# A change to a kernel

A Trainium2 kernel in raw Bass. Each change is traced through the code before it is run; then its result is given, and at the end why.

## The inputs

From the reference program:

~~~python
kernel_name = 'mk_perceiver_d1_seqx_r4_1c950a'
~~~

The reference program's inputs, by name, type and shape:

~~~text
x: float32 [64, 64, 256]
ctx_1024: float32 [64, 256, 256]
L0_xattn_Wq: float32 [256, 256]
L0_xattn_bq: float32 [256]
L0_xattn_Wkv: float32 [512, 256]
L0_xattn_bkv: float32 [512]
L0_xattn_q_gamma: float32 [16]
L0_xattn_q_beta: float32 [16]
L0_xattn_k_gamma: float32 [16]
L0_xattn_k_beta: float32 [16]
L0_xattn_Wproj: float32 [256, 256]
L0_xattn_bproj: float32 [256]
L0_attn_Wq: float32 [256, 256]
L0_attn_bq: float32 [256]
L0_attn_Wk: float32 [256, 256]
L0_attn_bk: float32 [256]
L0_attn_Wv: float32 [256, 256]
L0_attn_bv: float32 [256]
L0_attn_Wo: float32 [256, 256]
L0_attn_bo: float32 [256]
L0_attn_J_attn: float32 [16, 16, 16]
L0_attn_lambda_attn: float32 []
L0_ffn_router_w: float32 [256, 16]
L0_ffn_gate_w: float32 [16, 256, 128]
L0_ffn_up_w: float32 [16, 256, 128]
L0_ffn_down_w: float32 [16, 128, 256]
L0_ffn_shared_gate_w: float32 [256, 256]
L0_ffn_shared_up_w: float32 [256, 256]
L0_ffn_shared_down_w: float32 [256, 256]
~~~

## The kernel

This version passes the check below. Parts that the changes do not touch are left out, as marked.

~~~python
from contextlib import ExitStack
import numpy as np
import concourse.bass as bass
from concourse import mybir
ALU = mybir.AluOpType
ACT = mybir.ActivationFunctionType
AX = mybir.AxisListType
F32 = mybir.dt.float32
BF16 = mybir.dt.bfloat16
F32R = mybir.dt.float32r
I32 = mybir.dt.int32
U32 = mybir.dt.uint32
P = 128
DIM = 256
H, HD = 16, 16
B, N, M = 64, 64, 256
TOK = B * N
TILES = TOK // P
KD = DIM // P
HG = P // HD
G = H // HG
QG = 4
HP = H // 2
E, F = 16, 128
PAIRS = 2 * TOK
SLOTS = PAIRS // P + E
DEEP = 4
EPS = 1e-5
MASKED = -1e30
MAGIC = 1597463007.0
C_XT, C_Q = 1, 2
C_K, C_V = (0, 3), (4, 5)
C_USES, C_BANKS = 6, 2
A_QT, A_KT = 0, (1, 2)
A_MAX = 3
A_S = 11
A_OT = 19
A_USES, A_BANKS = 20, 2
B_XT, B_QK, B_V, B_QJ = 0, 1, 2, 3
B_S, B_PT, B_O = (4, 5), (6, 7), (8, 9)
B_WO, B_HT, B_GU, B_ST, B_Y = 10, 11, 12, 13, 14
B_USES, B_BANKS = 15, 3
class Event:
    def __init__(self, sem, k=1, per=1):
        self.sem, self.k, self.per = sem, k, per
    def of(self, tile):
        return tile * self.per + self.k
def freed(eng, event, tile, buffers=1):
    if not isinstance(tile, int) or tile >= buffers:
        eng.wait_ge(event.sem, tile * event.per + (event.k - buffers * event.per))
def ahead(eng, event, j, lag):
    if not isinstance(j, int) or j >= lag:
        eng.wait_ge(event.sem, event.of(j - lag))
def column(t, j):
    return t[:, j:j + 1] if isinstance(j, int) else t[:, bass.ds(j, 1)]
def row(t, j):
    return t[:, j, :] if isinstance(j, int) else t[:, bass.ds(j, 1), :].rearrange("p o m -> p (o m)")
def block_of(t, j):
    return t[j] if isinstance(j, int) else t[bass.ds(j, 1), :, :].rearrange("o p m -> p (o m)")
def perceiver_block(nc, w, out):
    x, ctxT = w["x"], w["ctxT"]
    with ExitStack() as ctx:
        def sb(name, shape, dt=F32):
            return ctx.enter_context(nc.sbuf_tensor(name, shape, dt))
        def sem(name):
            return ctx.enter_context(nc.semaphore(name))
# ... lines 67 to 70 left out
        wa = {n: sb("wa_" + n, [P, KD, DIM]) for n in "qkvo"}
        jmix = sb("jmix", [P, QG, P])
        w_route = sb("w_route", [P, KD, E])
        ws_gu = sb("ws_gu", [P, KD, 2 * DIM])
        ws_down = sb("ws_down", [P, KD, DIM])
        cols = sb("cols", [P, 15])
# ... lines 77 to 83 left out
        before = sb("before", [P, P])
# ... lines 85 to 125 left out
        x1T = sb("x1T", [P, KD, P])
# ... lines 127 to 178 left out
        rows_d = nc.dram_tensor("normalised_rows", (TOK, DIM), F32, kind="Internal").ap()
        base_d = nc.dram_tensor("rows_without_experts", (TOK, DIM), F32, kind="Internal").ap()
        y_d = nc.dram_tensor("expert_rows", (SLOTS * P, DIM), F32, kind="Internal").ap()
        ringC = ctx.enter_context(nc.psum_tensor("ringC", [P, C_BANKS, 512], F32))
        ringA = ctx.enter_context(nc.psum_tensor("ringA", [P, A_BANKS, 512], F32))
        oA = ctx.enter_context(nc.psum_tensor("oA", [P, 512], F32))
        ringB = ctx.enter_context(nc.psum_tensor("ringB", [P, B_BANKS, 512], F32))
        def bankA(u):
            return ringA[:, u % A_BANKS, :]
        def bankC(u):
            return ringC[:, u % C_BANKS, :]
        def bankB(u):
            return ringB[:, u % B_BANKS, :]
        def ring(name, banks, uses):
            full = [sem(f"full{name}{k}") for k in range(banks)]
            free = [sem(f"free{name}{k}") for k in range(banks)]
            return ([Event(full[u % banks], u // banks + 1, uses // banks) for u in range(uses)],
                    [Event(free[u % banks], u // banks + 1, uses // banks) for u in range(uses)])
        fullC, freeC = ring("C", C_BANKS, C_USES)
        fullA, freeA = ring("A", A_BANKS, A_USES)
        fullB, freeB = ring("B", B_BANKS, B_USES)
        def claim(pe, free, banks, u, tile):
            if u >= banks:
                pe.wait_ge(free[u - banks].sem, free[u - banks].of(tile))
            else:
                freed(pe, free[u + len(free) - banks], tile)
        def claimA(pe, u, tile):
            claim(pe, freeA, A_BANKS, u, tile)
        def claimC(pe, u, tile):
            claim(pe, freeC, C_BANKS, u, tile)
        def claimB(pe, u, tile):
            claim(pe, freeB, B_BANKS, u, tile)
        x1_ready, x2_ready, su_ready, qkT_ready = freeA[A_OT], freeB[B_WO], freeB[B_GU], freeB[B_QK]
# ... lines 212 to 227 left out
        out_done = [sem(f"out_done{c}") for c in range(DEEP)]
        ctx_in = [sem(f"ctx_in{k}") for k in range(KD)]
        def chain(name, *steps):
            one = sem(name)
            return {n: Event(one, k + 1, len(steps)) for k, n in enumerate(steps)}
        ev = {}
        for ln in "abc":
            ev.update(chain(f"{ln}_norm", f"{ln}_stats", f"{ln}_meanvar", f"{ln}_veps"))
            ev.update(chain(f"{ln}_rstd", f"{ln}_rstd"))
        ev.update(chain("newton", "s_eps", "s_shift", "newton_y0", *(f"newton_{s}" for n in range(3)
                        for s in (f"t{n}", f"u{n}", f"y{n + 1}"))))
        ev.update(chain("k_sq", "k_sq01", "k_sq23"))
        ev.update(chain("k_sum", "k_sum01", "k_sum23"))
        ev.update(chain("kn_ready", "kn01_ready", "kn23_ready"))
        ev.update(chain("qbdb_ready", "qbdb0_ready", "qbdb1_ready"))
        ev.update(chain("qbd_ready", "qbd0_ready", "qbd1_ready"))
        ev.update(chain("shift_ready", "shift0_ready", "shift1_ready"))
        ev.update(chain("pv", "pv0", "pv1", "pv2", "pv3"))
        ev.update(chain("heads_out", "rz0", "onlo0", "on0_ready", "rz1", "onlo1", "on1_ready"))
        ev.update(chain("z2", "z2_ready", "rz2_ready"))
        for n in ("ct_ready ct_rest_ready xn_ready xres_ready q_sq q_sum qn_ready x1n_ready x1b_ready q4_ready"
                  " oT_ready proj_full hT_ready route_full mx2_ready sh_ready ex_ready pn_ready h_ready th_ready sg_ready").split():
            ev.update(chain(n, n))
        for n in ("hot_ready hot_used ids_copied rows_turned rowsT_ready gu_ready eth_ready esg_ready esu_ready"
                  " esu_turned esuT_ready y_summed y_ready pos_copied half_summed res_ready").split():
            ev.update(chain(n, n))
        def bank(k):
            return ringC[:, k, :] if k < 2 else ringA[:, k - 2, :] if k < 4 else oA[:, :] if k == 4 else ringB[:, k - 5, :]
        block = ctx.enter_context(nc.Block())
        def rounds(eng, count, body, drain=0):
            for c in range(DEEP):
                body(c, c, 0)
            with eng.Fori(1, count // DEEP) as n:
                for c in range(DEEP):
                    body(n * DEEP + c, c, n)
            for c in range(drain):
                body(count + c, c, count // DEEP)
        def tiles(eng, step):
            for e in range(5):
                step(*(e - lag if e >= lag else None for lag in range(5)), (e - 1) % 2)
            with eng.Fori(2, TILES // 2 - 1) as n:
                for odd in range(2):
                    step(*(n * 2 + (odd + 1 - lag) for lag in range(5)), odd)
            for e in range(TILES - 1, TILES + 4):
                step(*(e - lag if e - lag < TILES else None for lag in range(5)), (e - 1) % 2)
# ... lines 273 to 275 left out
        def _(sp):
            def load(dst, src, done=weights_in):
                sp.dma_start(dst, src).then_inc(done, 16)
            def halves(name):
                return w[name].rearrange("(k p) n -> p k n", p=P)
            def load_cross_weights():
                load(cols[:, :], w["cols"])
                load(rows[:, :, :], w["rows"].partition_broadcast(P))
                load(wx_kv_in, halves("wx_kv"))
                load(wx_q[:, :, :], halves("wx_q"))
                load(wx_o[:, :, :], w["wx_o"])
                load(wa["o"][:, :, :], halves("wa_o"))
                load(ident[:, :], w["ident"])
                load(headmask[:, :], w["headmask"])
            def load_self_weights():
                for dst, name in ((wa["q"], "wa_q"), (wa["k"], "wa_k"), (wa["v"], "wa_v"), (w_route, "w_route"),
                                  (ws_down, "ws_down")):
                    load(dst[:, :, :], halves(name), self_weights_in)
                load(ws_gu[:, :, 0:DIM], halves("ws_gate"), self_weights_in)
                load(ws_gu[:, :, DIM:2 * DIM], halves("ws_up"), self_weights_in)
                load(jmix[:, :, :], w["jmix"], self_weights_in)
                load(quadmask[:, :], w["quadmask"], self_weights_in)
                load(causal[:, :], w["causal"], self_weights_in)
            def load_expert_weights():
                load(before[:, :], w["before"], expert_weights_in)
                load(numbers[:, :], w["numbers"].partition_broadcast(P), expert_weights_in)
                load(lane_no[:, :], w["lane_no"], expert_weights_in)
                load(w_down[:, :, :], w["e_down"].rearrange("e f d -> f e d"), expert_weights_in)
                for k in range(KD):
                    for half, name in enumerate(("e_gate", "e_up")):
                        load(w_gu[:, k, :, half * F:(half + 1) * F], w[name][:, k * P:(k + 1) * P, :].rearrange("e p f -> p e f"),
                             expert_weights_in)
            def load_tile(c):
                freed(sp, ev["ct_rest_ready"], c)
                for k in range(KD):
                    here = ctx_d[c, k] if isinstance(c, int) else \
                        ctx_d[bass.ds(c, 1), k, :, :, :].rearrange("o p b m -> p (o b) m")
                    sp.dma_start(ct_in[:, k, :, :], here).then_inc(ctx_in[k], 16)
                freed(sp, ev["xn_ready"], c)
                freed(sp, ev["xres_ready"], c)
                sp.dma_start(xt[:, :], block_of(x_d, c)).then_inc(x_in, 16)
            def step(e, c, a, b, d, s):
                if e is not None:
                    load_tile(e)
                if isinstance(e, int) and e == 0:
                    load_self_weights()
                if isinstance(e, int) and e == 2:
                    load_expert_weights()
                if d is not None:
                    sp.wait_ge(ev["h_ready"].sem, ev["h_ready"].of(d))
                    sp.dma_start(block_of(rows_t, d), h[:, :]).then_inc(h_out, 16)
                    sp.wait_ge(freeB[B_Y].sem, freeB[B_Y].of(d))
                    sp.dma_start(block_of(base_t, d), base[:, :]).then_inc(base_out, 16)
            rows_t = rows_d.rearrange("(t p) d -> t p d", p=P)
# ... lines 330 to 334 left out
            def store_y(j, c, n):
                sp.wait_ge(ev["y_ready"].sem, ev["y_ready"].of(j))
                sp.dma_start(block_of(y_t, j), y[:, c, :]).then_inc(y_out[c], 16)
            rounds(sp, SLOTS, store_y)
            def store_out(t, c, n):
                ahead(sp, ev["half_summed"], t, DEEP)
                sp.dma_start(base4[:, c, :], block_of(base_t, t)).then_inc(base_in[c], 16)
                if not isinstance(t, int) or t >= 2:
                    store_last(t - 2, (c - 2) % DEEP, n)
            def store_last(t, c, n):
                sp.wait_ge(ev["res_ready"].sem, ev["res_ready"].of(t))
                sp.dma_start(block_of(out_t, t), res[:, c, :]).then_inc(out_done[c], 16)
# ... lines 347 to 353 left out
        def _(pe):
# ... lines 355 to 360 left out
            def context_product(c, s, u, jj, part, halves=(0, 1)):
                if 0 in halves:
                    claimC(pe, u, c)
                if u == C_K[0] and 0 in halves:
                    pe.wait_ge(ev["ct_rest_ready"].sem, ev["ct_rest_ready"].of(c))
                for half in halves:
                    j = 2 * jj + half
# ... lines 368 to 373 left out
                if 1 in halves:
                    mm.then_inc(fullC[u].sem, 1)
            def turn(claim_, u, bank, full, src, tile):
                claim_(pe, u, tile)
                for k in range(KD):
                    mm = pe.transpose(bank(u)[:, k * P:(k + 1) * P], src[:, k * P:(k + 1) * P], ident[:, :])
                mm.then_inc(full[u].sem, 1)
            def project(claim_, u, bank, full, lhs, rhs, tile, n=DIM):
                claim_(pe, u, tile)
                for k in range(KD):
                    mm = pe.matmul(bank(u)[:, 0:n], lhs(k), rhs[:, k, 0:n], start=(k == 0), stop=(k == 1))
                mm.then_inc(full[u].sem, 1)
            def keys_turned(a, g):
                claimA(pe, A_KT[g], a)
                if g == 0:
                    pe.wait_ge(ev["kn23_ready"].sem, ev["kn23_ready"].of(a))
                for j in range(4):
                    mm = pe.transpose(bankA(A_KT[g])[:, j * P:(j + 1) * P], kn[:, j, g * P:(g + 1) * P], ident[:, :])
                mm.then_inc(fullA[A_KT[g]].sem, 1)
            def rough_scores(a, rounds_):
                for r in rounds_:
                    b, g, half = r // 4, r // 2 % 2, r % 2
                    u = A_MAX + r
                    claimA(pe, u, a)
                    if r == 0:
                        pe.wait_ge(freeA[A_KT[1]].sem, freeA[A_KT[1]].of(a))
                    if r in (0, 2):
                        pe.wait_ge(ev[f"qbdb{g}_ready"].sem, ev[f"qbdb{g}_ready"].of(a))
                    for c in range(2):
                        hh = 4 * half + 2 * c
                        mm = pe.matmul(bankA(u)[:, c * M:(c + 1) * M], qbdb[:, g, b, hh:hh + 2, :].rearrange("p a n -> p (a n)"),
                                       kTb[:, g, b * M:(b + 1) * M], start=True, stop=True)
                    mm.then_inc(fullA[u].sem, 1)
            def scores(a, r):
                b, g, mc = r // 4, r // 2 % 2, r % 2
                u = A_S + r
                claimA(pe, u, a)
                pe.matmul(bankA(u), kT[:, g, b * M + mc * P:b * M + (mc + 1) * P],
                          qbd[:, g, b, :, :].rearrange("p a n -> p (a n)"), start=True, stop=False)
                pe.wait_ge(ev[f"shift{b}_ready"].sem, ev[f"shift{b}_ready"].of(a))
                pe.matmul(bankA(u), negones[:, :], shift[:, b, 4 * g:4 * g + 4, :].rearrange("p a n -> p (a n)"),
                          start=False, stop=True).then_inc(fullA[u].sem, 1)
            def weighted(a, q):
                b, g = q // 2, q % 2
                pe.wait_ge(freeA[A_S + 2 * q + 1].sem, freeA[A_S + 2 * q + 1].of(a))
                if q == 0:
                    freed(pe, ev["on1_ready"], a)
                if q == 2:
                    pe.wait_ge(ev["on0_ready"].sem, ev["on0_ready"].of(a))
                for p4 in range(4):
                    hp = 4 * g + p4
                    for mc in range(2):
                        mm = pe.matmul(oA[:, hp * 34:hp * 34 + 33], pt[:, q % 2, mc, p4 * P:(p4 + 1) * P],
                                       va[:, 2 * b + mc, hp, 0:33], start=(mc == 0), stop=(mc == 1))
                mm.then_inc(ev[f"pv{q}"].sem, 1)
            def heads_turned(a):
                claimA(pe, A_OT, a)
                for b in range(2):
                    pe.wait_ge(ev[f"on{b}_ready"].sem, ev[f"on{b}_ready"].of(a))
                    mm = pe.transpose(bankA(A_OT)[:, b * P:(b + 1) * P], on[:, b, :, :].rearrange("p a d -> p (a d)"), ident[:, :])
                mm.then_inc(fullA[A_OT].sem, 1)
            def self_qk(b):
                if isinstance(b, int) and b == 0:
                    pe.wait_ge(self_weights_in, 16 * 10)
                claimB(pe, B_QK, b)
                pe.wait_ge(freeB[B_XT].sem, freeB[B_XT].of(b))
                for s, wt in enumerate((wa["q"], wa["k"])):
                    for g in range(G):
                        at = (s * G + g) * P
                        for k in range(KD):
                            mm = pe.matmul(bankB(B_QK)[:, at:at + P], wt[:, k, g * P:(g + 1) * P], x1T[:, k, :],
                                           start=(k == 0), stop=(k == 1))
                mm.then_inc(fullB[B_QK].sem, 1)
            def self_mix(b):
                if isinstance(b, int) and b == 0:
                    pe.wait_ge(self_weights_set, 1)
                claimB(pe, B_QJ, b)
                pe.wait_ge(ev["q4_ready"].sem, ev["q4_ready"].of(b))
                for q4 in range(QG):
                    mm = pe.matmul(bankB(B_QJ)[:, q4 * P:(q4 + 1) * P], jmix[:, q4, :], qk4[:, 0, q4, :], start=True, stop=True)
                mm.then_inc(fullB[B_QJ].sem, 1)
            def self_scores(b, g):
                claimB(pe, B_S[g], b)
                pe.wait_ge(bdt_ready.sem, bdt_ready.of(b))
                pe.wait_ge(qkT_ready.sem, qkT_ready.of(b))
                for p4 in range(4):
                    q4, j = 2 * g + p4 // 2, p4 % 2
                    for bb in range(2):
                        at = (p4 * 2 + bb) * N
                        mm = pe.matmul(bankB(B_S[g])[:, at:at + N],
                                       bd[:, q4, bb, 2 * j:2 * j + 2, :].rearrange("p a n -> p (a n)"),
                                       qk4[:, 1, q4, bb * N:(bb + 1) * N], start=True, stop=True)
                mm.then_inc(fullB[B_S[g]].sem, 1)
            def probs_turned(b, g):
                claimB(pe, B_PT[g], b)
                pe.wait_ge(ev["pn_ready"].sem, ev["pn_ready"].of(b))
                for p4 in range(4):
                    hp = 4 * g + p4
                    mm = pe.transpose(bankB(B_PT[g])[:, p4 * P:(p4 + 1) * P],
                                      pn[:, 2 * hp:2 * hp + 2, :].rearrange("p a n -> p (a n)"), ident[:, :])
                mm.then_inc(fullB[B_PT[g]].sem, 1)
            def self_weighted(b, bb):
                claimB(pe, B_O[bb], b)
                if bb == 0:
                    pe.wait_ge(freeB[B_V].sem, freeB[B_V].of(b))
                    pe.wait_ge(freeB[B_PT[1]].sem, freeB[B_PT[1]].of(b))
                pe.matmul(bankB(B_O[bb])[0:32, 0:HD], v2[:, 0, 0, :], v2[:, 0, 0, 0:HD], start=True, stop=True)
                lo = bb * N
                for g in range(G):
                    for odd in range(2):
                        for p4 in range(4):
                            hp = 4 * g + p4
                            mm = pe.matmul(bankB(B_O[bb])[32 * p4:32 * p4 + 32, g * N:(g + 1) * N],
                                           v2[lo:lo + N, hp, odd, :], pT[lo:lo + N, hp, odd * N:(odd + 1) * N],
                                           start=(odd == 0), stop=(odd == 1))
                mm.then_inc(fullB[B_O[bb]].sem, 1)
            def step(e, c, a, b, d, s):
                if c is not None:
                    context_product(c, s, C_K[0], 0, 0, (0,))
                if d is not None:
                    pe.wait_ge(su_ready.sem, su_ready.of(d))
                    turn(claimB, B_ST, bankB, fullB, su, d)
                if c is not None:
                    context_product(c, s, C_K[0], 0, 0, (1,))
                if d is not None:
                    pe.wait_ge(freeB[B_ST].sem, freeB[B_ST].of(d))
                    project(claimB, B_Y, bankB, fullB, lambda k: suT[:, k, :], ws_down, d)
                if b is not None:
                    pe.wait_ge(ev["x1n_ready"].sem, ev["x1n_ready"].of(b))
                    turn(claimB, B_XT, bankB, fullB, x1n, b)
                if a is not None:
                    rough_scores(a, (0, 1))
                if b is not None:
                    self_qk(b)
                if c is not None:
                    pe.wait_ge(ev["xn_ready"].sem, ev["xn_ready"].of(c))
                    turn(claimC, C_XT, bankC, fullC, xn, c)
                if a is not None:
                    rough_scores(a, (2, 3))
                if b is not None:
                    project(claimB, B_V, bankB, fullB, lambda k: x1T[:, k, :], wa["v"], b)
                if a is not None:
                    rough_scores(a, (4,))
                if c is not None:
                    pe.wait_ge(freeC[C_XT].sem, freeC[C_XT].of(c))
                    project(claimC, C_Q, bankC, fullC, lambda k: xnT[:, k, :], wx_q, c)
                if a is not None:
                    rough_scores(a, (5,))
                    rough_scores(a, (6, 7))
                if b is not None:
                    self_mix(b)
                if a is not None:
                    for r in range(4):
                        scores(a, r)
                    weighted(a, 0)
                if b is not None:
                    self_scores(b, 0)
                    self_scores(b, 1)
                if a is not None:
                    weighted(a, 1)
                    scores(a, 4)
                    scores(a, 5)
                if c is not None:
                    context_product(c, s, C_K[1], 1, 0)
                if a is not None:
# ... lines 539 to 553 left out
                if b is not None:
                    pe.wait_ge(o2T_ready.sem, o2T_ready.of(b))
                    project(claimB, B_WO, bankB, fullB, lambda k: o2T[:, k, :, :].rearrange("p a n -> p (a n)"), wa["o"], b)
                if c is not None:
                    context_product(c, s, C_V[1], 1, 1)
# ... lines 559 to 564 left out
                if c is not None:
                    pe.wait_ge(ev["qn_ready"].sem, ev["qn_ready"].of(c))
                    turn(claimA, A_QT, bankA, fullA, qn, c)
                if b is not None:
# ... lines 569 to 590 left out
            def place(t, c, n):
                for k in range(2):
                    q = 2 * (c % 2) + k
                    if k == 0:
                        pe.wait_ge(ev["hot_ready"].sem, ev["hot_ready"].of(t))
                    mm = pe.matmul(bank(2)[:, 0:2 * SLOTS], at_slot[:, q, :], at_column[:, q, :], start=False, stop=False,
                                   skip_group_check=True)
                mm.then_inc(ev["hot_used"].sem, 1)
# ... lines 599 to 604 left out
                def now(lag):
                    i = j - lag
                    return not isinstance(i, int) or 0 <= i < SLOTS, i, (c - lag) % DEEP
# ... lines 608 to 641 left out
        def _(act):
            act.wait_ge(weights_set, 1)
            def values(c, jj):
                u = C_V[jj]
                act.wait_ge(fullC[u].sem, fullC[u].of(c))
                if jj == 0:
                    freed(act, ev["pv3"], c)
                act.activation(va[:, 2 * jj:2 * jj + 2, :, 0:32],
                               bankC(u).rearrange("p (j h d) -> p j h d", j=2, d=32), ACT.Copy).then_inc(freeC[u].sem, 1)
            def squares(c, jj):
                u = C_K[jj]
                act.wait_ge(freeC[u].sem, freeC[u].of(c))
                freed(act, ev[("k_sum01", "k_sum23")[jj]], c)
                act.activation(ksq[:, 2 * jj:2 * jj + 2, :], kc[:, 2 * jj:2 * jj + 2, :], ACT.Square)\
                    .then_inc(ev[("k_sq01", "k_sq23")[jj]].sem, 1)
            def exponential(a, r):
                act.wait_ge(fullA[A_S + r].sem, fullA[A_S + r].of(a))
                q = r // 2
                if r % 2 == 0:
                    if q >= 2:
                        act.wait_ge(ev[f"pv{q - 2}"].sem, ev[f"pv{q - 2}"].of(a))
                    else:
                        freed(act, ev[f"pv{q + 2}"], a)
                act.activation(pt[:, q % 2, r % 2, :], bankA(A_S + r), ACT.Exp).then_inc(freeA[A_S + r].sem, 1)
            def rows_of(dst, bank_, full, done, b):
                act.wait_ge(full.sem, full.of(b))
                act.copy(dst[:, :, :].rearrange("p k n -> p (k n)"), bank_[:, 0:DIM]).then_inc(done.sem, 1)
            def keys_in(c, g):
                act.wait_ge(fullA[A_KT[g]].sem, fullA[A_KT[g]].of(c))
                if g == 0:
                    freed(act, fullA[A_S + 7], c)
                act.activation(kT[:, g, :], bankA(A_KT[g]), ACT.Identity, bias=cols[:, 3:4], scale=cols[:, 2:3])
                act.activation(kTb[:, g, :], bankA(A_KT[g]), ACT.Identity, bias=cols[:, 3:4], scale=cols[:, 2:3])\
                    .then_inc(freeA[A_KT[g]].sem, 1)
            def queries_or_keys(b, side, done):
                act.wait_ge(fullB[B_QK].sem, fullB[B_QK].of(b))
                freed(act, fullB[B_S[1]], b)
                for q4 in range(QG):
                    g, lo = q4 // 2, q4 % 2 * (P // 2)
                    raw = bankB(B_QK)[lo:lo + P // 2, (side * G + g) * P:(side * G + g + 1) * P]
                    bias = cols[lo:lo + P // 2, 4 + 2 * side + g:5 + 2 * side + g]
                    quarter = cols[lo:lo + P // 2, 13 + g:14 + g]
                    act.activation(qk4[P // 2:P, side, q4, :], raw, ACT.Tanh, bias=bias)
                    ins = act.activation(qk4[0:P // 2, side, q4, :], raw, ACT.Identity,
                                         bias=bias if side else quarter, scale=1.0 if side else HD ** -0.5)
                ins.then_inc(done.sem, 1)
            def rough_queries(a, g):
                act.wait_ge(ev[f"qbd{g}_ready"].sem, ev[f"qbd{g}_ready"].of(a))
                act.copy(qbdb[:, g, :, :, :], qbd[:, g, :, :, :]).then_inc(ev[f"qbdb{g}_ready"].sem, 1)
            def step(e, c, a, b, d, s):
                if d is not None:
                    freed(act, fullB[B_Y], d)
                    rows_of(suT, bankB(B_ST), fullB[B_ST], freeB[B_ST], d)
                if b is not None:
                    freed(act, fullB[B_V], b)
                    rows_of(x1T, bankB(B_XT), fullB[B_XT], freeB[B_XT], b)
                if a is not None:
                    rough_queries(a, 1)
                if b is not None:
                    queries_or_keys(b, 0, ev["q4_ready"])
                if c is not None:
                    freed(act, fullC[C_Q], c)
                    rows_of(xnT, bankC(C_XT), fullC[C_XT], freeC[C_XT], c)
                if b is not None:
                    queries_or_keys(b, 1, qkT_ready)
                if c is not None:
                    squares(c, 0)
                if b is not None:
                    act.wait_ge(fullB[B_V].sem, fullB[B_V].of(b))
                    freed(act, fullB[B_O[1]], b)
                    vv = bankB(B_V)[:, 0:DIM].rearrange("p (h o d) -> p h o d", o=2, d=HD)
                    act.activation(v2[:, :, 0, 0:HD], vv[:, :, 0, :], ACT.Copy)
                    act.activation(v2[:, :, 1, HD:2 * HD], vv[:, :, 1, :], ACT.Copy).then_inc(freeB[B_V].sem, 1)
                if c is not None:
                    act.wait_ge(freeC[C_Q].sem, freeC[C_Q].of(c))
                    freed(act, ev["q_sum"], c)
                    act.activation(qsq[:, :], qc[:, :], ACT.Square).then_inc(ev["q_sq"].sem, 1)
                if a is not None:
                    for r in range(6):
# ... lines 721 to 730 left out
                if b is not None:
                    for g in range(G):
                        act.wait_ge(fullB[B_PT[g]].sem, fullB[B_PT[g]].of(b))
                        if g == 0:
                            freed(act, fullB[B_O[1]], b)
                        act.copy(pT[:, 4 * g:4 * g + 4, :].rearrange("p a n -> p (a n)"), bankB(B_PT[g])).then_inc(freeB[B_PT[g]].sem, 1)
                if b is not None:
                    freed(act, fullB[B_WO], b)
                    for bb in range(2):
                        act.wait_ge(fullB[B_O[bb]].sem, fullB[B_O[bb]].of(b))
                        act.activation(o2T[:, :, bb, :], bankB(B_O[bb])[:, 0:P].rearrange("p (g n) -> p g n", g=G), ACT.Copy)\
                            .then_inc(freeB[B_O[bb]].sem, 1)
                if c is not None:
                    values(c, 0)
# ... lines 745 to 752 left out
                if c is not None:
                    act.wait_ge(fullA[A_QT].sem, fullA[A_QT].of(c))
                    freed(act, ev["qbd1_ready"], c)
                    act.activation(qT[:, :, :].rearrange("p k n -> p (k n)"), bankA(A_QT)[:, 0:DIM], ACT.Identity,
                                   bias=cols[:, 1:2], scale=cols[:, 0:1]).then_inc(freeA[A_QT].sem, 1)
                if b is not None:
                    freed(act, fullB[B_GU], b)
                    rows_of(hT, bankB(B_HT), fullB[B_HT], ev["hT_ready"], b)
                if c is not None:
                    keys_in(c, 0)
                if b is not None:
                    act.wait_ge(fullB[B_GU].sem, fullB[B_GU].of(b))
                    freed(act, ev["sg_ready"], b)
                    act.activation(th[:, :], bankB(B_GU)[:, 0:DIM], ACT.Tanh, scale=0.5).then_inc(ev["th_ready"].sem, 1)
                if c is not None:
                    keys_in(c, 1)
                    rough_queries(c, 0)
            tiles(act, step)
            act.wait_ge(routed, 2)
            act.activation(prob, tmp, ACT.Exp).then_inc(exps_ready, 1)
            act.wait_ge(ids_ready, 1)
            def expert(j, c, n):
                def now(lag):
                    i = j - lag
                    return not isinstance(i, int) or 0 <= i < SLOTS, i, (c - lag) % DEEP
                go, i, s = now(0)
                if go:
                    act.wait_ge(ev["rows_turned"].sem, ev["rows_turned"].of(i))
                    ahead(act, ev["gu_ready"], i, 2)
# ... lines 782 to 794 left out
        def _(pool):
            pool.wait_ge(weights_set, 1)
            def step(e, c, a, b, d, s):
# ... lines 798 to 800 left out
                if b is not None:
                    freed(pool, x2_ready, b)
                    pool.tensor_tensor(x1b[:, :], x1[:, :], rows[:, 3, :], ALU.add).then_inc(ev["x1b_ready"].sem, 1)
                if c is not None:
                    freed(pool, x1_ready, c, buffers=2)
                    pool.tensor_tensor(xres[:, s, :], xt[:, :], rows[:, 2, :], ALU.add).then_inc(ev["xres_ready"].sem, 1)
                if a is not None:
                    for bb in range(2):
# ... lines 809 to 813 left out
                if e is not None:
                    pool.wait_ge(ev["ct_ready"].sem, ev["ct_ready"].of(e))
                    pool.tensor_tensor(ct_rest[:, 1 - s, :, :, :], ct_in[:, :, :, :], ct[:, 1 - s, :, :, :].bitcast(F32),
                                       ALU.subtract).then_inc(ev["ct_rest_ready"].sem, 1)
                if b is not None:
                    pool.wait_ge(ev["mx2_ready"].sem, ev["mx2_ready"].of(b))
# ... lines 820 to 843 left out
            def gather(j, c, n):
                if not (isinstance(n, int) and n == 0):
                    pool.wait_ge(rows_in[c], 16 * n)
                pool.tensor_copy(now_ids[:, c:c + 1], column(ids, j)).then_inc(ev["ids_copied"].sem, 1)
                pool.wait_ge(ev["ids_copied"].sem, ev["ids_copied"].of(j))
                ahead(pool, ev["rows_turned"], j, DEEP)
                pool.tensor_tensor(idle[:, :], lane_no[:, :], lane_no[:, :], ALU.add)
                pool.indirect_dma_start(out=xg[:, c, :], out_offset=None, in_=rows_d[:, :],
                                        in_offset=bass.IndirectOffsetOnAxis(ap=now_ids[:, c:c + 1], axis=0)).then_inc(rows_in[c], 16)
# ... lines 853 to 870 left out
        def _(dve):
# ... lines 872 to 876 left out
            dve.wait_ge(weights_in, 16 * 8)
            dve.tensor_copy(bcol, cols[:, 9:13].unsqueeze(2).to_broadcast([P, 4, P])).then_inc(setup_dve, 1)
            dve.tensor_reduce(wmean[:, :, 0:H], wx_q[:, :, :].rearrange("p k (h d) -> p k h d", d=HD), AX.X, ALU.add)
            dve.tensor_reduce(wmean[:, :, H:2 * H], wx_kv_in[:, :, 0:DIM].rearrange("p k (h d) -> p k h d", d=HD), AX.X, ALU.add)
# ... lines 881 to 899 left out
            def normalise(t, ln, src, dst, pre, done):
                dve.bn_stats(ln[:, 0:6], src[:, :]).then_inc(ev[pre + "_stats"].sem, 1)
                dve.wait_ge(ev[pre + "_stats"].sem, ev[pre + "_stats"].of(t))
                dve.memset(ln[:, 15:16], 0.0)
                dve.bn_aggr(ln[:, 6:8], ln[:, 0:6]).then_inc(ev[pre + "_meanvar"].sem, 1)
                dve.wait_ge(ev[pre + "_meanvar"].sem, ev[pre + "_meanvar"].of(t))
                dve.tensor_scalar(ln[:, 8:9], ln[:, 7:8], EPS, None, ALU.add).then_inc(ev[pre + "_veps"].sem, 1)
            def normalised(t, ln, src, dst, pre, done):
                dve.wait_ge(ev[pre + "_rstd"].sem, ev[pre + "_rstd"].of(t))
                dve.tensor_scalar(dst[:, :], src[:, :], ln[:, 6:7], ln[:, 9:10], ALU.subtract, ALU.mult).then_inc(ev[done].sem, 1)
            def keys(a, jj):
                u = C_K[jj]
                dve.wait_ge(fullC[u].sem, fullC[u].of(a))
                if jj == 0:
                    freed(dve, ev["kn23_ready"], a)
                dve.tensor_tensor(kc[:, 2 * jj:2 * jj + 2, :], bankC(u).rearrange("p (j n) -> p j n", j=2),
                                  rows[:, 1, :].unsqueeze(1).to_broadcast([P, 2, DIM]), ALU.add).then_inc(freeC[u].sem, 1)
            def sums(a, jj):
                dve.wait_ge(ev[("k_sq01", "k_sq23")[jj]].sem, ev[("k_sq01", "k_sq23")[jj]].of(a))
                dve.tensor_reduce(ss[:, H * (1 + 2 * jj):H * (3 + 2 * jj)],
                                  ksq[:, 2 * jj:2 * jj + 2, :].rearrange("p j (h d) -> p (j h) d", d=HD), AX.X, ALU.add)\
                    .then_inc(ev[("k_sum01", "k_sum23")[jj]].sem, 1)
# ... lines 922 to 940 left out
            def blocks(dst, src, mask):
                shape = [P, 2, mask.shape[1], N]
                return dict(out=dst, in0=src.unsqueeze(2).to_broadcast(shape),
                            in1=mask[:, :].unsqueeze(1).unsqueeze(3).to_broadcast(shape), op=ALU.mult)
            def query_blocks(c, g):
                dve.tensor_tensor(**blocks(qbd[:, g, :, :, :], qT[:, g, :].rearrange("p (b n) -> p b n", b=2), headmask))\
                    .then_inc(ev[f"qbd{g}_ready"].sem, 1)
            def maxima(a, rounds_):
                for r in rounds_:
                    bb, u = r // 4, A_MAX + r
                    dve.wait_ge(fullA[u].sem, fullA[u].of(a))
                    if r % 4 == 0:
                        freed(dve, ev[f"shift{bb}_ready"], a)
                    dve.tensor_reduce(mx[:, bb, 2 * (r % 4):2 * (r % 4) + 2], bankA(u).rearrange("p (c m) -> p c m", c=2),
                                      AX.X, ALU.max).then_inc(freeA[u].sem, 1)
            def heads_out(a, bb):
                oo = oA[:, 0:HP * 34].rearrange("p (a e) -> p a e", e=34)
                dve.wait_ge(ev[f"pv{2 * bb + 1}"].sem, ev[f"pv{2 * bb + 1}"].of(a))
                dve.reciprocal(rz[:, bb, :], oo[:, :, 32]).then_inc(ev[f"rz{bb}"].sem, 1)
                dve.wait_ge(ev[f"rz{bb}"].sem, ev[f"rz{bb}"].of(a))
                freed(dve, fullA[A_OT], a)
                for odd in range(2):
                    lo = odd * N
                    dve.tensor_tensor(on[lo:lo + N, bb, :, :], oo[lo:lo + N, :, odd * HD:(odd + 1) * HD],
                                      rz[lo:lo + N, bb, :].unsqueeze(2).to_broadcast([N, HP, HD]), ALU.mult)\
                        .then_inc(ev[(f"onlo{bb}", f"on{bb}_ready")[odd]].sem, 1)
            def step(e, c, a, b, d, s):
                if d is not None:
                    dve.wait_ge(fullB[B_Y].sem, fullB[B_Y].of(d))
                    if not isinstance(d, int) or d > 0:
                        dve.wait_ge(base_out, 16 * d)
                    dve.tensor_tensor(base[:, :], bankB(B_Y)[:, 0:DIM], x2[:, :], ALU.add).then_inc(freeB[B_Y].sem, 1)
                if c is not None:
                    dve.wait_ge(x_in, c * 16 + 16)
                    normalise(c, lnA, xt, xn, "a", "xn_ready")
                    keys(c, 0)
                    freed(dve, fullC[C_XT], c)
                    normalised(c, lnA, xt, xn, "a", "xn_ready")
                if a is not None:
                    maxima(a, (0, 1))
                    maxima(a, (2, 3, 4))
                if c is not None:
                    dve.wait_ge(fullC[C_Q].sem, fullC[C_Q].of(c))
                    dve.tensor_tensor(qc[:, :], bankC(C_Q)[:, 0:DIM], rows[:, 0, :], ALU.add).then_inc(freeC[C_Q].sem, 1)
                if a is not None:
                    maxima(a, (5, 6, 7))
                if b is not None:
                    if isinstance(b, int) and b == 0:
                        dve.wait_ge(self_weights_in, 16 * 10)
                        dve.tensor_scalar(jmix[P // 2:P, :, :], jmix[P // 2:P, :, :], cols[P // 2:P, 8:9], None, ALU.mult)
                        dve.tensor_scalar(ws_down[:, :, :], ws_down[:, :, :], 0.5, None, ALU.mult).then_inc(self_weights_set, 1)
                    dve.wait_ge(fullB[B_QJ].sem, fullB[B_QJ].of(b))
                    freed(dve, fullB[B_S[1]], b)
                    for q4 in range(QG):
                        ins = dve.tensor_tensor(**blocks(bd[:, q4, :, :, :], bankB(B_QJ)[:, q4 * P:(q4 + 1) * P]
                                                         .rearrange("p (b n) -> p b n", b=2), quadmask))
                    ins.then_inc(bdt_ready.sem, 1)
                if e is not None:
                    for k in range(KD):
                        dve.wait_ge(ctx_in[k], e * 16 + 16)
                    freed(dve, fullC[C_V[1]], e, buffers=2)
                    dve.tensor_copy(ct[:, 1 - s, :, :, :], ct_in[:, :, :, :]).then_inc(ev["ct_ready"].sem, 1)
                if c is not None:
                    dve.wait_ge(ev["q_sq"].sem, ev["q_sq"].of(c))
                    dve.tensor_reduce(ss[:, 0:H], qsq[:, :].rearrange("p (h d) -> p h d", d=HD), AX.X, ALU.add).then_inc(ev["q_sum"].sem, 1)
                if b is not None:
                    for g in range(G):
                        dve.wait_ge(fullB[B_S[g]].sem, fullB[B_S[g]].of(b))
                        if g == 0:
                            freed(dve, ev["sh_ready"], b)
                        dve.scalar_tensor_tensor(sc[:, 8 * g:8 * g + 8, :], bankB(B_S[g]).rearrange("p (a n) -> p a n", n=N), 1.0,
                                                 causal[:, :].unsqueeze(1).to_broadcast([P, 8, N]), ALU.mult, ALU.add)\
                            .then_inc(freeB[B_S[g]].sem, 1)
                    for g in range(G):
                        dve.wait_ge(freeB[B_S[g]].sem, freeB[B_S[g]].of(b))
                    dve.tensor_reduce(mx2[:, :], sc[:, :, :], AX.X, ALU.max).then_inc(ev["mx2_ready"].sem, 1)
                if a is not None:
# ... lines 1018 to 1028 left out
                if c is not None:
# ... lines 1030 to 1032 left out
                    dve.tensor_tensor(qn[:, :].rearrange("p (h d) -> p h d", d=HD), qc[:, :].rearrange("p (h d) -> p h d", d=HD),
                                      rr[:, 0:H].unsqueeze(2).to_broadcast([P, H, HD]), ALU.mult).then_inc(ev["qn_ready"].sem, 1)
                if a is not None:
                    heads_out(a, 1)
                if b is not None:
                    dve.wait_ge(fullB[B_WO].sem, fullB[B_WO].of(b))
                    dve.wait_ge(ev["x1b_ready"].sem, ev["x1b_ready"].of(b))
                    freed(dve, freeB[B_Y], b)
                    dve.tensor_tensor(x2[:, :], bankB(B_WO)[:, 0:DIM], x1b[:, :], ALU.add).then_inc(x2_ready.sem, 1)
                    dve.wait_ge(x2_ready.sem, x2_ready.of(b))
                    normalise(b, lnC, x2, h, "c", "h_ready")
# ... lines 1044 to 1048 left out
                if a is not None:
                    dve.wait_ge(ev["proj_full"].sem, ev["proj_full"].of(a))
                    dve.wait_ge(ev["xres_ready"].sem, ev["xres_ready"].of(a))
                    freed(dve, ev["x1b_ready"], a)
                    freed(dve, ev["x1n_ready"], a)
# ... lines 1054 to 1059 left out
                if b is not None:
                    dve.wait_ge(ev["route_full"].sem, ev["route_full"].of(b))
                    dve.tensor_copy(row(logits, b), bankB(B_HT)[:, DIM:DIM + E]).then_inc(freeB[B_HT].sem, 1)
                if c is not None:
                    dve.wait_ge(freeA[A_QT].sem, freeA[A_QT].of(c))
# ... lines 1065 to 1067 left out
                if b is not None:
                    dve.wait_ge(ev["th_ready"].sem, ev["th_ready"].of(b))
                    dve.scalar_tensor_tensor(sg[:, :], th[:, :], 1.0, bankB(B_GU)[:, 0:DIM], ALU.add, ALU.mult).then_inc(ev["sg_ready"].sem, 1)
                    dve.wait_ge(ev["sg_ready"].sem, ev["sg_ready"].of(b))
                    freed(dve, fullB[B_ST], b)
                    dve.tensor_tensor(su[:, :], sg[:, :], bankB(B_GU)[:, DIM:2 * DIM], ALU.mult).then_inc(su_ready.sem, 1)
                if c is not None:
                    query_blocks(c, 1)
# ... lines 1076 to 1079 left out
            def link(ins):
                steps[0] += 1
                ins.then_inc(routed, 1)
                dve.wait_ge(routed, steps[0])
            def te(v):
                return v.rearrange("p (t e) -> p t e", e=E)
            def by_tile(v):
                return v.unsqueeze(2).to_broadcast([P, TILES, E])
# ... lines 1088 to 1145 left out
            def hots(t, c, n):
                if not isinstance(t, int) or t >= 2:
                    dve.wait_ge(ev["hot_used"].sem, ev["hot_used"].of(t - 2))
                for k in range(2):
                    q = 2 * (c % 2) + k
                    dve.tensor_scalar(at_slot[:, q, :], lane, column(in_tile[:, k, :], t), None, ALU.is_equal)
                    dve.tensor_scalar(at_column[:, q, 0:SLOTS], slot_tile, column(of_tile[:, k, :], t), lane_no[:, :],
                                      ALU.is_equal, ALU.mult)
                    ins = dve.tensor_scalar(at_column[:, q, SLOTS:2 * SLOTS], slot_tile, column(of_tile[:, k, :], t),
                                            column(tile_no, t), ALU.is_equal, ALU.mult)
                ins.then_inc(ev["hot_ready"].sem, 1)
# ... lines 1157 to 1162 left out
                def now(lag):
                    i = j - lag
                    return not isinstance(i, int) or 0 <= i < SLOTS, i, (c - lag) % DEEP
# ... lines 1166 to 1182 left out
            def combine(t, c, n):
                dve.wait_ge(base_in[c], 16 * n + 16)
                dve.wait_ge(yg_in[c], 32 * n + 32)
                if not (isinstance(n, int) and n == 0):
                    dve.wait_ge(out_done[c], 16 * n)
                dve.scalar_tensor_tensor(res[:, c, :], yg[:, c, 0, :], column(coef[:, 0, :], t), base4[:, c, :], ALU.mult, ALU.add)\
                    .then_inc(ev["half_summed"].sem, 1)
                dve.wait_ge(ev["half_summed"].sem, ev["half_summed"].of(t))
                dve.scalar_tensor_tensor(res[:, c, :], yg[:, c, 1, :], column(coef[:, 1, :], t), res[:, c, :], ALU.mult, ALU.add)\
                    .then_inc(ev["res_ready"].sem, 1)
            rounds(dve, TILES, combine)
def laid_out(a):
    def t(m):
        return np.ascontiguousarray(m.T)
    def col(v):
        return v.reshape(-1, P).T
    def per_head(v):
        return np.tile(v, HG).reshape(P, 1)
# ... lines 1201 to 1203 left out
    jmix = np.zeros((QG, 2, H // QG, HD, 2, H // QG, HD), f32)
# ... lines 1205 to 1208 left out
    d = {
# ... lines 1210 to 1216 left out
        "cols": np.ascontiguousarray(np.concatenate(
            [per_head(a["L0_xattn_q_gamma"]), per_head(a["L0_xattn_q_beta"]),
             per_head(a["L0_xattn_k_gamma"]), per_head(a["L0_xattn_k_beta"]),
             col(a["L0_attn_bq"]), col(a["L0_attn_bk"]), np.tile(a["L0_attn_lambda_attn"].reshape(1, 1), (P, 1)),
# ... lines 1221 to 1230 left out
        "causal": np.tile(np.where(q[None] > q[:, None], MASKED, 0).astype(f32), (2, 1)),
    }
    return {n: np.ascontiguousarray(v) for n, v in d.items()}
def kernel(**inputs):
    import numpy as _np
    import concourse.bacc as _bacc
    from concourse import mybir as _mybir
    from concourse.bass_utils import run_bass_kernel_spmd as _run
    nc = _bacc.Bacc("TRN2", target_bir_lowering=False, num_devices=1)
    arrays = laid_out({n: _np.asarray(a) for n, a in inputs.items()})
    aps = {n: nc.dram_tensor(f"in_{n}", a.shape, _mybir.dt.from_np(a.dtype), kind="ExternalInput").ap() for n, a in arrays.items()}
    out = nc.dram_tensor("out", (TOK, DIM), F32, kind="ExternalOutput").ap()
    perceiver_block(nc, aps, out)
    r = _run(nc, [{f"in_{n}": a for n, a in arrays.items()}], core_ids=[0])
    return r.results[0]["out"].reshape(B, N, DIM)
~~~

## The check

Each version is built for the chip and then run in the instruction-level simulator with its race detector on. The run must end, and the outputs must be finite and agree with the reference within bounds. A version can fail by a data race, a semaphore race, a deadlock, NaN or inf, wrong values, a read of memory that it has not written, or a refusal by the build. The simulator fills memory that was never written with NaN and refuses most reads of bytes that still belong to an earlier tile.

## Change 1, to the kernel above

~~~diff
--- before.py
+++ after.py
@@ -432,18 +432,19 @@
                     pe.wait_ge(ev[f"on{b}_ready"].sem, ev[f"on{b}_ready"].of(a))
                     mm = pe.transpose(bankA(A_OT)[:, b * P:(b + 1) * P], on[:, b, :, :].rearrange("p a d -> p (a d)"), ident[:, :])
                 mm.then_inc(fullA[A_OT].sem, 1)
-            def self_qk(b):
-                if isinstance(b, int) and b == 0:
-                    pe.wait_ge(self_weights_in, 16 * 10)
-                claimB(pe, B_QK, b)
-                pe.wait_ge(freeB[B_XT].sem, freeB[B_XT].of(b))
-                for s, wt in enumerate((wa["q"], wa["k"])):
-                    for g in range(G):
-                        at = (s * G + g) * P
-                        for k in range(KD):
-                            mm = pe.matmul(bankB(B_QK)[:, at:at + P], wt[:, k, g * P:(g + 1) * P], x1T[:, k, :],
-                                           start=(k == 0), stop=(k == 1))
-                mm.then_inc(fullB[B_QK].sem, 1)
+            def self_qk(b, side):
+                if side == 0:
+                    if isinstance(b, int) and b == 0:
+                        pe.wait_ge(self_weights_in, 16 * 10)
+                    claimB(pe, B_QK, b)
+                    pe.wait_ge(freeB[B_XT].sem, freeB[B_XT].of(b))
+                for g in range(G):
+                    at = (side * G + g) * P
+                    for k in range(KD):
+                        mm = pe.matmul(bankB(B_QK)[:, at:at + P], wa["qk"[side]][:, k, g * P:(g + 1) * P], x1T[:, k, :],
+                                       start=(k == 0), stop=(k == 1))
+                if side == 1:
+                    mm.then_inc(fullB[B_QK].sem, 1)
             def self_mix(b):
                 if isinstance(b, int) and b == 0:
                     pe.wait_ge(self_weights_set, 1)
@@ -502,14 +503,18 @@
                     pe.wait_ge(ev["x1n_ready"].sem, ev["x1n_ready"].of(b))
                     turn(claimB, B_XT, bankB, fullB, x1n, b)
                 if a is not None:
-                    rough_scores(a, (0, 1))
-                if b is not None:
-                    self_qk(b)
+                    rough_scores(a, (0, 1,))
+                if b is not None:
+                    self_qk(b, 0)
+                if a is not None:
+                    rough_scores(a, (2,))
+                if b is not None:
+                    self_qk(b, 1)
                 if c is not None:
                     pe.wait_ge(ev["xn_ready"].sem, ev["xn_ready"].of(c))
                     turn(claimC, C_XT, bankC, fullC, xn, c)
                 if a is not None:
-                    rough_scores(a, (2, 3))
+                    rough_scores(a, (3,))
                 if b is not None:
                     project(claimB, B_V, bankB, fullB, lambda k: x1T[:, k, :], wa["v"], b)
                 if a is not None:
@@ -518,11 +523,11 @@
                     pe.wait_ge(freeC[C_XT].sem, freeC[C_XT].of(c))
                     project(claimC, C_Q, bankC, fullC, lambda k: xnT[:, k, :], wx_q, c)
                 if a is not None:
-                    rough_scores(a, (5,))
-                    rough_scores(a, (6, 7))
+                    rough_scores(a, (5, 6,))
                 if b is not None:
                     self_mix(b)
                 if a is not None:
+                    rough_scores(a, (7,))
                     for r in range(4):
                         scores(a, r)
                     weighted(a, 0)
@@ -692,6 +697,8 @@
                 if d is not None:
                     freed(act, fullB[B_Y], d)
                     rows_of(suT, bankB(B_ST), fullB[B_ST], freeB[B_ST], d)
+                if a is not None:
+                    rough_queries(a, 0)
                 if b is not None:
                     freed(act, fullB[B_V], b)
                     rows_of(x1T, bankB(B_XT), fullB[B_XT], freeB[B_XT], b)
@@ -766,7 +773,6 @@
                     act.activation(th[:, :], bankB(B_GU)[:, 0:DIM], ACT.Tanh, scale=0.5).then_inc(ev["th_ready"].sem, 1)
                 if c is not None:
                     keys_in(c, 1)
-                    rough_queries(c, 0)
             tiles(act, step)
             act.wait_ge(routed, 2)
             act.activation(prob, tmp, ACT.Exp).then_inc(exps_ready, 1)
@@ -970,6 +976,11 @@
                     if not isinstance(d, int) or d > 0:
                         dve.wait_ge(base_out, 16 * d)
                     dve.tensor_tensor(base[:, :], bankB(B_Y)[:, 0:DIM], x2[:, :], ALU.add).then_inc(freeB[B_Y].sem, 1)
+                if b is not None:
+                    if isinstance(b, int) and b == 0:
+                        dve.wait_ge(self_weights_in, 16 * 10)
+                        dve.tensor_scalar(jmix[P // 2:P, :, :], jmix[P // 2:P, :, :], cols[P // 2:P, 8:9], None, ALU.mult)
+                        dve.tensor_scalar(ws_down[:, :, :], ws_down[:, :, :], 0.5, None, ALU.mult).then_inc(self_weights_set, 1)
                 if c is not None:
                     dve.wait_ge(x_in, c * 16 + 16)
                     normalise(c, lnA, xt, xn, "a", "xn_ready")
@@ -985,10 +996,6 @@
                 if a is not None:
                     maxima(a, (5, 6, 7))
                 if b is not None:
-                    if isinstance(b, int) and b == 0:
-                        dve.wait_ge(self_weights_in, 16 * 10)
-                        dve.tensor_scalar(jmix[P // 2:P, :, :], jmix[P // 2:P, :, :], cols[P // 2:P, 8:9], None, ALU.mult)
-                        dve.tensor_scalar(ws_down[:, :, :], ws_down[:, :, :], 0.5, None, ALU.mult).then_inc(self_weights_set, 1)
                     dve.wait_ge(fullB[B_QJ].sem, fullB[B_QJ].of(b))
                     freed(dve, fullB[B_S[1]], b)
                     for q4 in range(QG):
~~~

### Trace

1. Hunks in the diff's order.
 - `self_qk(b, side)`: the function is cut into two halves. It touches ringB use B_QK (u=1, bank 1), `wa["qk"[side]]`, `x1T`, `fullB[B_QK]` and `freeB[B_XT]`.
 - PE `step`, first part: the rough scores are regrouped to (0,1), half of self_qk, (2), other half, `turn` C_XT, (3). This touches ringA uses 3 to 6.
 - PE `step`, second part: (5,6) comes before `self_mix` and (7) after it. This touches ringA uses 8 to 10 and B_QJ.
 - ACT `step`: `rough_queries(a, 0)` is added after the suT copy. It touches `qbd[:,0]`, `qbdb[:,0]` and the semaphore `qbdb_ready`.
 - ACT `step`, end: `rough_queries(c, 0)` is removed.
 - DVE `step`: the one-time scaling of `jmix` and `ws_down` (wait on `self_weights_in`, increment of `self_weights_set`) moves from after `maxima(a, (5, 6, 7))` to before the c block.

2. Names in self_qk. `"qk"[0]` is "q" and `"qk"[1]` is "k". `wa = {n: ... for n in "qkvo"}` holds both, and the indexing `[:, k, g*P:(g+1)*P]` has the same shape as before. The offsets `(side * G + g) * P` are 0 and 128 for side 0, and 256 and 384 for side 1, with G=2. All four 128-column groups fit the 512-column bank, as in the old loop.

3. Accumulation across the split. Could the matmuls issued between the halves disturb B_QK? Each group is two matmuls, k=0 with start and k=1 with stop, and no group straddles the cut. The intervening r=2 writes ringA. A later start in the same bank clears written bits but not data, as the Trainium skill's PSUM page states, so the finished q columns survive.

4. Release of B_QK. `claimB` and the `freeB[B_XT]` wait occur at side 0 only, and side 1 follows on the same queue. `mm.then_inc(fullB[B_QK].sem, 1)` fires once per tile, after the last matmul of side 1. The TensorE page says matmuls complete in program order, so side 0 has landed as well. ACT reads the bank only after `act.wait_ge(fullB[B_QK].sem, ...)`, so no reader meets PE in bank 1 between the halves. `x1T` is rewritten only after `freed(act, fullB[B_V], b)`, and B_V is projected after side 1.

5. Tile index of the moved ACT copy. `tiles` gives c lag 1 and a lag 2. At e=1 c=0; at e=2 a=0. In the loop at n=2, odd=0: e=5, c=4, a=3. At the last trips, e=TILES+1 has a=TILES-1. With TILES=32 that is a=31 at e=33, which is within `range(TILES - 1, TILES + 4)`. Every tile 0..31 gets one `rough_queries(., 0)`.

6. The chain semaphore. `chain("qbdb_ready", "qbdb0_ready", "qbdb1_ready")` gives of(a)=2a+1 and 2a+2. Old ACT order: 0 at the end of a step, 1 in the next. New ACT order: 0, then the x1T copy, then 1, in one step. Values for tile 0 are 1 and 2, for tile 3 they are 7 and 8, for tile 31 they are 63 and 64. The strict alternation holds, and one engine makes all increments, so each wait is met by its own increment.

7. Does the late copy read valid `qbd`, and can it overwrite `qbdb` too soon? It waits on `qbd0_ready`.of(a), which DVE raises in `query_blocks(c, 0)` one step earlier. That DVE instruction follows `maxima` of the preceding tile, and `maxima` waited on `fullA` of r=0..7. So the PE reads of `qbdb[:,0]` for that tile (r=0,1,4,5) had completed, and ACT's overwrite is ordered behind them.

8. In the other direction, could DVE overwrite `qbd[:,0]` with tile c while ACT still copies tile a? ACT's copy raises qbdb0, PE r=0 waits on it, `fullA[3]` follows, and DVE passes `maxima(a, (0, 1))` before it reaches `query_blocks` late in the step. That chain closes it. Exactly where the call for g=0 stands is left out (1065-1067), but it follows the `freeA[A_QT]` wait, far below `maxima`.

9. ACT/PE waiting at the start of a step. PE: context product, B_ST, B_Y, B_XT, then r=0 waits on qbdb0. ACT: the suT copy waits on B_ST, which PE issued earlier; then the copy of g=0, needing only the previous DVE step; then x1T, needing B_XT. PE's r=0 therefore waits on nothing later than ACT's second item. PE then does r=1, and side 0, which needs the x1T copy.

10. r=2 now stands before side 1. Its waits: `claimA(5)` needs `freeA[3]`, from `maxima` r=0, and `qbdb1_ready`. ACT issues `rough_queries(a,1)` after x1T and before `queries_or_keys(b,0)`, the first ACT item that needs `fullB[B_QK]`. So ACT does not need side 1 in order to release r=2. DVE before `maxima` r=0 needs C_K[0] (already issued by PE), `x_in`, `a_rstd` (Pool's first item of the step), `self_weights_in` at b=0, and older tiles. No cycle.

11. Next stretch. The C_XT turn needs xn_ready, which DVE raises before `maxima`. r=3 claims use 6, needing r=1's maximum; r=4 claims 7, needing r=2's. C_Q needs the xnT copy; ACT reaches it after `queries_or_keys(b,0)`, which needs side 1, already issued. r=5 claims use 8 (r=3) and r=6 claims use 9 (r=4). DVE does `maxima` (2,3,4) before it waits on C_Q, so both are released.

12. r=7 behind `self_mix`. DVE blocks in `maxima` r=7 until PE passes `self_mix`. `self_mix(0)` waits `self_weights_set`, 1. Does DVE raise that only after r=7? At e=3, b=0 and a=1; the scaling now stands before the c block, hence before every `maxima` of this step. The other waits of `self_mix`, `freeB[B_XT]` and `q4_ready`, come from ACT items already fed. r=7 then claims use 10, needing `freeA[8]`, r=5's maximum, which DVE issues after the C_Q add. The scores claim uses 11 and 12 from r=6 and r=7. The order is free of a cycle.

13. The moved scaling. Its wait 16*10=160 is met by ten SP loads (five in the loop, gate, up, jmix, quadmask, causal) issued at e=0; none depends on DVE's step 3. `cols` is covered by DVE's `weights_in` wait. `jmix` is first read by `self_mix(0)` after the wait; `ws_down` is first read at d=0, e=4, later on PE than that wait. The next DVE users, `quadmask` and `causal`, still follow the same wait. Its new neighbours write `lnA`, `kc` and `xn`, so no bytes are shared.

14. End trips. At e=2, a=0 and b is None: PE runs r=0..7 with no self_qk. At e=34, a is None and b=31: the halves run back to back. Both are consistent with ACT and DVE.

15. Weighing. Parts of `step` are left out, so the verdict rests on the printed lines. The riskiest new access is r=7 behind `self_mix(0)`; the relocated `.then_inc(self_weights_set, 1)` ahead of `maxima` closes it. The late `qbdb` copy is closed by `qbd0_ready` on one side and `maxima` on the other. The forecast is that the version will pass.

Verdict before the run: it passes the check (chance of passing: 91 in 100).

### Result

The version passed the check.

## Why change 1 passed

A near version failed with a data race:

~~~text
PsumBankConflict: PSUM bank conflict (core 0): Activation READ(ringB) and the earlier PE WRITE(ringB) both use PSUM bank 6, partitions 0-31, and nothing orders them: the earlier instruction is PE instruction #222 and engine Activation is only synchronized with PE instructions through #216.
Prior Instruction I-635 :  PE Matmult out=[dt.float32@ringB_set+896:[[1536, 128], [1, 128]]] in=[dt.float32@x1T_set+128:[[256, 128], [1, 128]], dt.float32@wa_k_set+384:[[512, 128], [1, 128]]] start_tensor_calc=False stop_tensor_calc=True tile_size=(128, 128) tile_position=(0, 0)  update:S[fullB1]++1
[cut]
~~~

From that version to this one (the hunks that bear on the fault; 4 others are left out):

~~~diff
--- before.py
+++ after.py
@@ -246,5 +246,5 @@
         ev.update(chain("heads_out", "rz0", "onlo0", "on0_ready", "rz1", "onlo1", "on1_ready"))
         ev.update(chain("z2", "z2_ready", "rz2_ready"))
-        for n in ("q_full ct_ready ct_rest_ready xn_ready xres_ready q_sq q_sum qn_ready x1n_ready x1b_ready q4_ready"
+        for n in ("ct_ready ct_rest_ready xn_ready xres_ready q_sq q_sum qn_ready x1n_ready x1b_ready q4_ready"
                   " oT_ready proj_full hT_ready route_full mx2_ready sh_ready ex_ready pn_ready h_ready th_ready sg_ready").split():
             ev.update(chain(n, n))
@@ -444,5 +444,6 @@
                         mm = pe.matmul(bankB(B_QK)[:, at:at + P], wa["qk"[side]][:, k, g * P:(g + 1) * P], x1T[:, k, :],
                                        start=(k == 0), stop=(k == 1))
-                mm.then_inc((ev["q_full"], fullB[B_QK])[side].sem, 1)
+                if side == 1:
+                    mm.then_inc(fullB[B_QK].sem, 1)
             def self_mix(b):
                 if isinstance(b, int) and b == 0:
@@ -681,6 +680,5 @@
                     .then_inc(freeA[A_KT[g]].sem, 1)
             def queries_or_keys(b, side, done):
-                full = (ev["q_full"], fullB[B_QK])[side]
-                act.wait_ge(full.sem, full.of(b))
+                act.wait_ge(fullB[B_QK].sem, fullB[B_QK].of(b))
                 freed(act, fullB[B_S[1]], b)
                 for q4 in range(QG):
~~~

The riskiest point is the cut in `self_qk`: both halves write one bank, use B_QK (ringB bank 1, PSUM bank 6 after ringC's two, ringA's two and oA). Side 0 writes columns 0 to 255, and side 1 writes 256 to 511. ACT must not read the finished q columns while PE still writes the k columns.

Two lines keep this right: `if side == 1:` guarding `mm.then_inc(fullB[B_QK].sem, 1)`, and `act.wait_ge(fullB[B_QK].sem, fullB[B_QK].of(b))` for both calls of `queries_or_keys`.

The near version raised `ev["q_full"]` after side 0 and let ACT's side 0 read on it. The message names PE #222 at `ringB_set+896`, which is 512+384: side 1, g=1. Its `wa_k_set+384` is k=1, g=1, and it updates `fullB1`, so it is the last matmul of side 1. ACT was synchronized only through #216, likely the last matmul of side 0.

The columns are disjoint, but the rule, in the message and on the PSUM page alike, goes by bank and 32-partition quadrant. The page measured TensorE-write against ScalarE-read collisions on trn2 at disjoint columns too; this kernel on a chip is not run.

The trace in hindsight. The forecast was right. Step 4 decided it: the single `fullB[B_QK]` increment after side 1, with ACT reading only behind it, is exactly what the near version lacked. The offsets 0, 128, 256, 384, the chain values 63 and 64 for tile 31, the claims of uses 5 to 12 and the wait of 160 all recount correctly. Steps 7 and 8 rest partly on the left-out place of the g=0 call of `query_blocks`, as step 8 says. The pass settles that doubt for the simulator, and likewise the deadlock questions of steps 9 to 12.

To carry over. When a producer's work in one PSUM bank is split in two, check that no other engine is let in after the first half with nothing to order it and the second half: without that order, disjoint columns of the same bank and quadrant still conflict.
